# Transformer decoder layer: top-k causal attention, gated experts, ternary quantised feed-forward layer

A Trainium2 kernel in raw Bass, and a series of changes to it. Each change is traced through the code, then its result is given.

The kernel handles 16 batch entries as 8 units of two and runs them through a software pipeline of 32 slots per iteration. `build_schedule` puts each step into a slot with an offset `off`; iteration u runs a step for unit u - off, and each engine walks its own steps in slot order, within a slot in the order of the `put` calls. TensorE works through score, projection and expert matmuls, with most small products sharing the bank `ps_misc`, which `take_misc` hands from one PE user to the next. ScalarE, VectorE and GpSimd copy, select, normalise and sum, and the sync engine issues all loads and stores. Only counting semaphores order one engine against another, and the first iterations also prepare the expert weights in two staging buffers.

## The inputs

The reference program's inputs, by name, type and shape:

~~~text
x: float32 [16, 128, 256]
ctx_512: float32 [16, 128, 128]
itok_BxS2xS_0_7: int32 [16, 128, 128]
L0_attn_Wq: float32 [256, 256]
L0_attn_bq: float32 [256]
L0_attn_Wk: float32 [256, 256]
L0_attn_bk: float32 [256]
L0_attn_Wv: float32 [256, 256]
L0_attn_bv: float32 [256]
L0_attn_Wo: float32 [256, 256]
L0_attn_bo: float32 [256]
L0_xattn_proj_in: float32 [8, 512, 256]
L0_xattn_proj_out: float32 [8, 256, 512]
L0_ffn_weight: float32 [256, 256]
~~~

## The kernel

This version passes the check below. Parts that the changes do not touch are left out, as marked.

~~~python
from contextlib import ExitStack
import concourse.bass as bass
from concourse import mybir
ALU = mybir.AluOpType
ACT = mybir.ActivationFunctionType
AX_X = mybir.AxisListType.X
F32 = mybir.dt.float32
BF16 = mybir.dt.bfloat16
F16 = mybir.dt.float16
I32 = mybir.dt.int32
P = 128
BATCH, SEQ, D = 16, 128, 256
HEADS = 16
DH = D // HEADS
TOPK = 32
EXPERTS, HIDDEN = 8, 512
CD = D // P
CH = HIDDEN // P
UB = 2
UT = UB * SEQ
UNITS = BATCH // UB
HG = P // DH
GROUPS = HEADS // HG
TILES = UB * GROUPS
QB = P // HG
BLOCKS = SEQ // QB
FREE_BLOCKS = TOPK // QB
HALF = BLOCKS // 2
VW = DH + 1
SCALE = DH ** -0.5
EPS = 1e-5
MASKED = -1e30
TAKEN = -3e38
ROUND = 1.5 * 2.0 ** 23
QPOS, QNEG = 7, 8
RING_STEPS = 2 * EXPERTS
STAGED = 2
EXPONENT = 1 << 23
def block_at(j):
    return QB * j * (j + 1) // 2
def prob_at(j):
    return 64 * j if j < HALF else 64 * HALF + P * (j - HALF)
S_COLS = block_at(BLOCKS)
P_COLS = prob_at(BLOCKS)
SEL_FROM = prob_at(FREE_BLOCKS)
ROUNDS = TOPK // 8
STAGES = 2 * ROUNDS - 1
SEL_GROUP = (BLOCKS - FREE_BLOCKS) // 2
SEL_STEPS = 2 * STAGES
def expert_steps():
    steps = [("L1", 0, 0), ("L1", 0, 1)]
    for e in range(1, EXPERTS):
        steps += [("L1", e, 0), ("L2", e - 1, 0), ("L1", e, 1), ("L2", e - 1, 1)]
    return steps + [("L2", EXPERTS - 1, 0), ("L2", EXPERTS - 1, 1)]
SLOTS = 4 * EXPERTS
LAG = 11
PREP_SLOTS = 6
def build_schedule(iteration):
    steps = expert_steps()
    at = [[] for _ in range(SLOTS + 4)]
    def put(slot, engine, name, off, *args):
        at[slot].append((engine, name, off, args))
    for s in range(SLOTS):
        kind, e, i = steps[(s - LAG) % SLOTS]
        put(s, "pe", kind, 1 if s >= LAG else 2, e, i)
        if kind == "L1":
            put(s, "act", "relu", 1 if s >= LAG else 2, e, i)
            put(s, "pool", "h_low", 1 if s >= LAG else 2, e, i)
        kind, e, i = steps[(s - LAG - 2) % SLOTS]
        if kind == "L2":
            put(s, "dve", "gated_sum", 1 if s >= LAG + 2 else 2, e, i)
    for k in range(TILES):
        b = 8 * k
        put(b, "dve", "first_max", 0, k)
        put(b + 1, "act", "exp", 0, k)
        for r in range(STAGES):
            put(b + 1 + r // 2, "dve", "select", 0, k, r)
        put(b + 5, "dve", "keep", 0, k)
        n, s = (k + 1, b + 1) if k < TILES - 1 else (0, b + 2)
        put(s, "pe", "scores", 0 if k < TILES - 1 else -1, n)
        put(s + 1, "act", "copy_scores", 0 if k < TILES - 1 else -1, n)
        off, b = (0, b + 8) if k < TILES - 1 else (1, 0)
        b -= 1 if off == 0 else 0
        for half in range(2):
            put(b + half, "pe", "turn_probs", off, k, half)
            put(b + half, "act", "copy_probs", off, k, half)
        put(b + 3, "pe", "attend", off, k)
        put(b + 3, "dve", "normalise", off, k)
    put(0, "sp", "load_ctx", 1)
    put(0, "sp", "load_x", 1)
    put(4, "pe", "v", 0)
    put(4, "act", "copy_v", 0)
    put(5, "sp", "load_xt", -1)
    put(3, "pool", "x_plus_bo", 1)
    put(5, "pe", "turn_o", 1)
    put(5, "act", "copy_ot", 1)
    put(6, "pe", "out_proj", 1)
    put(6, "dve", "ln1_stats", 1)
    put(6, "pool", "rstd", 1, 0)
    put(7, "dve", "ln1_apply", 1)
    put(8, "pe", "turn_x1", 1)
    put(8, "act", "x1t_high", 1)
    put(8, "dve", "x1t_low", 1)
    put(9, "dve", "gate_sums", 1)
    put(13, "dve", "gate_scale", 1)
    put(13, "dve", "ln2_stats", 2)
    put(13, "pool", "rstd", 2, 1)
    put(15, "dve", "ln2_apply", 2)
    put(16, "pe", "turn_x2", 2)
    put(16, "act", "x2t_high", 2)
    put(16, "dve", "x2t_low", 2)
    put(17, "pe", "hadamard", 2)
    put(17, "dve", "quantise", 2)
    put(18, "act", "to_q4", 2)
    put(20, "pe", "turn_q4", 2)
    put(20, "act", "copy_q4t", 2)
    put(21, "pe", "ffn", 2)
    put(22, "dve", "ln3_stats", 2)
    put(22, "pool", "rstd", 2, 2)
    put(23, "dve", "ln3_apply", 2)
    put(23, "sp", "store", 2)
    put(19, "pe", "q", -1)
    put(19, "act", "copy_q", -1)
    put(22, "pe", "k", -1)
    put(22, "act", "copy_k", -1)
    for k in range(TILES):
        put(22 + k, "pool", "spread_q", -1, k)
    for e in range(EXPERTS):
        it, slot = divmod(PREP_SLOTS * e, SLOTS)
        if it == iteration:
            put(slot, "sp", "load_w", it, e)
            put(slot, "act", "w_squares", it, e)
            put(slot + 1, "pe", "w_sum", it, e)
            put(slot + 1, "dve", "w_scale", it, e)
            put(slot + 2, "act", "w_high", it, e)
            put(slot + 2, "dve", "w1_low", it, e)
            put(slot + 2, "pool", "w2_low", it, e)
    if iteration == 0:
        put(4, "act", "ffn_abs", 0)
        put(5, "pe", "ffn_sum", 0)
        put(6, "dve", "ffn_ternary", 0)
    return [x for slot in at for x in slot]
SCHEDULE = build_schedule(None)
FIRST_SCHEDULES = {0: build_schedule(0), 1: build_schedule(1)}
FIRST_LOOP, LAST_LOOP = 2, UNITS - 2
ITERATIONS = UNITS + 2
def decoder_layer(nc, x, xt, ctx_w, itok, wqt, bq, wkt, bk, wvt, bv, wot, bo, w1t, w2t, ffnt,
                  c_ident, c_hadamard, c_causal, c_heads, out):
    with ExitStack() as stack:
        def sb(name, shape, dt=F32):
            return stack.enter_context(nc.sbuf_tensor(name, shape, dt))
        def sem(name):
            return stack.enter_context(nc.semaphore(name))
        def bank(name):
            return stack.enter_context(nc.psum_tensor(name, [P, 512], F32))
        wq_sb, wk_sb, wv_sb, wo_sb = (sb(n, [P, CD, D]) for n in ("wq_sb", "wk_sb", "wv_sb", "wo_sb"))
        bq_sb, bk_sb, bv_sb = (sb(n, [P, CD]) for n in ("bq_sb", "bk_sb", "bv_sb"))
        bo_sb = sb("bo_sb", [P, D])
        w1_hi, w1_lo = (sb(n, [P, EXPERTS, CD, HIDDEN], F16) for n in ("w1_hi", "w1_lo"))
        w2_hi, w2_lo = (sb(n, [P, EXPERTS, CH, D], F16) for n in ("w2_hi", "w2_lo"))
        w1_raw = sb("w1_raw", [P, STAGED, CD, HIDDEN])
        w2_raw = sb("w2_raw", [P, STAGED, CH, D])
        w_sq = sb("w_sq", [P, EXPERTS, 2])
        w_ms = sb("w_ms", [P, EXPERTS, 2])
        w_half = sb("w_half", [P, EXPERTS, 2], I32)
        w_pow = sb("w_pow", [P, EXPERTS, 2])
        w_inv = sb("w_inv", [P, EXPERTS, 2])
        w_undo = sb("w_undo", [P, EXPERTS])
        had_sb = sb("had_sb", [P, CD, D])
# ... lines 170 to 260 left out
        MISC = {
# ... lines 262 to 267 left out
        }
        def walk(engine, step, eng):
            def iteration(u, inside):
                for e, name, off, args in (SCHEDULE if inside else FIRST_SCHEDULES.get(u, SCHEDULE)):
                    if e == engine and (inside or 0 <= u - off < UNITS):
                        step(name, u - off, off, *args)
            for u in range(-1, FIRST_LOOP):
                iteration(u, False)
            with eng.Fori(FIRST_LOOP, LAST_LOOP + 1) as u:
                iteration(u, True)
            for u in range(LAST_LOOP + 1, ITERATIONS):
                iteration(u, False)
        def wait(eng, s, value):
            if not isinstance(value, int) or value > 0:
                eng.wait_ge(s, value)
        block = stack.enter_context(nc.Block())
        @block.sync
        def _(sp):
            def rows(a):
                return a.rearrange("(c p) n -> p c n", p=P)
            def load_xt(v):
                wait(sp, v_ready, v)
                sp.dma_start(xt_sb[:, :, :], rows(xt)[:, :, bass.ds(v * UT, UT)]).then_inc(s_xt, 16)
            def step(name, v, off, *args):
                if name == "load_xt":
                    if not isinstance(v, int) or v > 0:
                        load_xt(v)
                elif name == "load_x":
                    wait(sp, xb_ready, v)
                    sp.dma_start(x_sb[:, :, :], x.rearrange("b s d -> s b d")[:, bass.ds(v * UB, UB), :])\
                        .then_inc(s_x, 16)
                elif name == "load_ctx":
                    wait(sp, gate_summed, v)
                    sp.dma_start(ctx_sb[:, :, :], ctx_w.rearrange("b s k -> s b k")[:, bass.ds(v * UB, UB), :])\
                        .then_inc(s_ctx, 16)
                    sp.dma_start(itok_sb[:, :, :], itok.rearrange("b s k -> s b k")[:, bass.ds(v * UB, UB), :])\
                        .then_inc(s_ctx, 16)
                elif name == "load_w":
                    e, = args
                    wait(sp, w1_low_ready, e - STAGED + 1)
                    wait(sp, w2_low_ready, e - STAGED + 1)
                    sp.dma_start(w1_raw[:, e % STAGED, :, :], rows(w1t[e])).then_inc(w_loaded[e % STAGED], 16)
                    sp.dma_start(w2_raw[:, e % STAGED, :, :], rows(w2t[e])).then_inc(w_loaded[e % STAGED], 16)
                elif name == "store":
                    sp.wait_ge(out_ready, v + 1)
                    sp.dma_start(out.rearrange("b s d -> s b d")[:, bass.ds(v * UB, UB), :], out_sb[:, :, :])\
                        .then_inc(s_store, 16)
            sp.dma_start(wq_sb[:, :, :], rows(wqt)).then_inc(s_qk, 16)
            load_xt(0)
            sp.dma_start(wk_sb[:, :, :], rows(wkt)).then_inc(s_qk, 16)
            for dst, src in ((bq_sb, bq), (bk_sb, bk), (head_mask, c_heads), (causal, c_causal), (ident, c_ident)):
                sp.dma_start(dst[:, :], src[:, :]).then_inc(s_const, 16)
            sp.dma_start(wv_sb[:, :, :], rows(wvt)).then_inc(s_vo, 16)
            sp.dma_start(ffn_sb[:, :, :], rows(ffnt)).then_inc(s_ffnw, 16)
            sp.dma_start(had_sb[:, :, :], rows(c_hadamard)).then_inc(s_ffnw, 16)
            sp.dma_start(wo_sb[:, :, :], rows(wot)).then_inc(s_vo, 16)
            sp.dma_start(bv_sb[:, :], bv[:, :]).then_inc(s_vo, 16)
            sp.dma_start(bo_sb[:, :], bo.rearrange("(a n) -> a n", a=1).broadcast_to([P, D])).then_inc(s_vo, 16)
            walk("sp", step, sp)
            sp.wait_ge(s_store, 16 * UNITS)
        CONSTS = 5 * 16
        @block.gpsimd
        def _(pool):
            nc.gpsimd.memset(minus_half[:, :], -0.5)
            nc.gpsimd.memset(ones[:, :], 1.0)
            nc.gpsimd.memset(v_sb[:, :, DH:VW], 1.0)
            nc.gpsimd.memset(pt_sb[:, :, :, :, :], 0.0).then_inc(pool_const, 1)
            pool.wait_ge(s_const, CONSTS)
            def step(name, v, off, *args):
                if name == "spread_q":
                    k, = args
                    b, g = divmod(k, GROUPS)
                    pool.wait_ge(q_copied, v + 1)
                    wait(pool, s_ready, 2 * (TILES * (v - 1) + k) + 2)
                    q_in = qt_sb[:, g, b * SEQ:(b + 1) * SEQ].rearrange("p (j a q) -> p j a q", a=1, q=QB)
                    nc.gpsimd.tensor_tensor(
                        q_spread[:, k, :, :, :], q_in.broadcast_to([P, BLOCKS, HG, QB]),
                        head_mask[:, :].rearrange("p (a h c) -> p a h c", a=1, c=1).broadcast_to([P, BLOCKS, HG, QB]),
                        ALU.mult).then_inc(spread_ready, 1)
                elif name == "x_plus_bo":
                    pool.wait_ge(s_x, 16 * (v + 1))
                    if isinstance(v, int) and v == 0:
                        pool.wait_ge(s_vo, 64)
                    wait(pool, t1_ready, v)
                    for b in range(UB):
                        last = nc.gpsimd.tensor_tensor(xb_sb[:, b, :], x_sb[:, b, :], bo_sb[:, :], ALU.add)
                    last.then_inc(xb_ready, 1)
                elif name == "h_low":
                    e, z = args
                    i = RING_STEPS * v + 2 * e + z
                    pool.wait_ge(relu_done, 2 * i + 2)
                    wait(pool, l2_done, RING_STEPS * v + 2 * e - 2)
                    nc.gpsimd.tensor_tensor(h_lo[:, e % 2, 2 * z:2 * z + 2, :], h_raw[:, z, :, :],
                                            h_hi[:, e % 2, 2 * z:2 * z + 2, :], ALU.subtract)\
                        .then_inc(h_low_done, 1)
                elif name == "w2_low":
                    e, = args
                    raw, hi = w2_raw[:, e % STAGED, :, :], w2_hi[:, e, :, :]
                    pool.wait_ge(w_high_ready, e + 1)
                    nc.gpsimd.tensor_scalar(raw, raw, w_pow[:, e, 1:2], 1.0, ALU.mult, ALU.mult)\
                        .then_inc(w_low_step, 1)
                    pool.wait_ge(w_low_step, e + 1)
                    nc.gpsimd.tensor_tensor(w2_lo[:, e, :, :], raw, hi, ALU.subtract).then_inc(w2_low_ready, 1)
                elif name == "rstd":
                    i, = args
                    pool.wait_ge(stat_step[i], 2 * (v + 1))
                    pool.sem_inc(pool_held, 1)
                    nc.gpsimd.tensor_scalar(var_eps[:, i, :], meanvar[:, i, :, 1], EPS, None, ALU.add)\
                        .then_inc(eps_added[i], 1)
                    pool.wait_ge(eps_added[i], v + 1)
                    nc.gpsimd.tensor_tensor(rstd[:, i, :], var_eps[:, i, :], minus_half[:, :], ALU.pow)\
                        .then_inc(rstd_ready[i], 1)
            walk("pool", step, pool)
        @block.scalar
        def _(act):
            act.wait_ge(s_const, CONSTS)
            act.activation(ident_h[:, :], ident[:, :], ACT.Copy)
            act.activation(causal_h[:, :], causal[:, :], ACT.Copy).then_inc(cast_done, 1)
            def step(name, v, off, *args):
                n = TILES * v + args[0] if name in ("exp", "copy_scores", "copy_probs") else None
                if name == "copy_q" or name == "copy_k":
# ... lines 389 to 391 left out
                    if name == "copy_q":
                        wait(act, spread_ready, TILES * v)
                    for g in range(GROUPS):
                        last = act.activation(dst[:, g, :], ps_misc[:, g * UT:(g + 1) * UT], ACT.Identity,
# ... lines 396 to 401 left out
                elif name == "copy_scores":
                    k, = args
                    wait(act, p_ready, n - 1)
                    act.wait_ge(s_ready, 2 * n + 1)
                    act.activation(s_sb[:, k % 2, block_at(HALF):S_COLS], ps_hi[:, 0:S_COLS - block_at(HALF)],
# ... lines 407 to 410 left out
                elif name == "exp":
                    k, = args
                    act.wait_ge(nmax_ready, n + 1)
                    wait(act, p_ready, n - 1)
                    wait(act, pt_ready, 2 * n - 2)
                    for j in range(BLOCKS):
                        m = QB * (j + 1)
# ... lines 418 to 422 left out
                elif name == "copy_probs":
                    k, half = args
                    rows = P if half else P // 2
                    act.wait_ge(pt_ready, 2 * n + half + 1)
                    wait(act, pv_ready, n - 1)
                    act.activation(
                        pt_sb[0:rows, k % 2, :, HALF * half:HALF * (half + 1), :].rearrange("p h j q -> p j h q"),
# ... lines 430 to 445 left out
                elif name == "relu":
                    e, z = args
                    i = RING_STEPS * v + 2 * e + z
                    act.wait_ge(l1_done, i + 1)
                    wait(act, l2_done, RING_STEPS * v + 2 * e - 2)
                    act.activation(h_hi[:, e % 2, 2 * z:2 * z + 2, :],
                                   ps_z[z][:, :].rearrange("p (c t) -> p c t", c=2), ACT.Relu)\
                        .then_inc(relu_done, 1)
                    wait(act, h_low_done, i - 1)
                    act.activation(h_raw[:, z, :, :],
                                   ps_z[z][:, :].rearrange("p (c t) -> p c t", c=2), ACT.Relu)\
# ... lines 457 to 461 left out
                elif name == "w_squares":
# ... lines 463 to 466 left out
                    act.activation(w2_hi[:, e, :, :], w2_raw[:, e % STAGED, :, :], ACT.Square,
                                   accum_out=w_sq[:, e, 1:2]).then_inc(w_squared, 1)
                elif name == "w_high":
                    e, = args
# ... lines 471 to 484 left out
        def _(pe):
            misc_before = [None]
            def take_misc(name, v, off, k=0):
                if misc_before[0] is not None:
                    s, per_unit, count, v0, off0, k0 = misc_before[0]
                    if not isinstance(v, int) and isinstance(v0, int):
                        v0 = v + (off - off0 - 1)
                    elif isinstance(v, int) and not isinstance(v0, int):
                        v0 = LAST_LOOP - off0
                    pe.wait_ge(s, v0 * per_unit + count(k0))
                misc_before[0] = (*MISC[name], v, off, k)
            def project(w, ready):
                for g in range(GROUPS):
                    for c in range(CD):
                        last = pe.matmul(ps_misc[:, g * UT:(g + 1) * UT], w[:, c, g * P:(g + 1) * P],
                                         xt_sb[:, c, :], start=c == 0, stop=c == CD - 1)
                last.then_inc(ready, 1)
            def rows_by(lhs_parts, rhs, ready):
                terms = [(lhs, c) for c in range(CD) for lhs in lhs_parts]
                for b in range(UB):
                    for n, (lhs, c) in enumerate(terms):
                        last = pe.matmul(ps_misc[:, b * D:(b + 1) * D], lhs[:, c, b * SEQ:(b + 1) * SEQ],
                                         rhs[:, c, :], start=n == 0, stop=n == len(terms) - 1)
                last.then_inc(ready, 1)
            def turn(src, idn, ready, dst):
                for c in range(CD):
                    for b in range(UB):
                        last = pe.transpose(dst[:, c * UT + b * SEQ:c * UT + (b + 1) * SEQ],
                                            src[:, b, c * P:(c + 1) * P], idn[:, :])
                last.then_inc(ready, 1)
            def step(name, v, off, *args):
                if name in MISC:
                    take_misc(name, v, off, *args)
# ... lines 518 to 532 left out
                elif name == "scores":
# ... lines 534 to 540 left out
                    for half, ps in ((1, ps_hi), (0, ps_lo)):
                        wait(pe, s_copied, 2 * n - half)
                        base, end = block_at(HALF * half), block_at(HALF * (half + 1))
                        pe.matmul(ps[:, 0:end - base], ident_h[:, :], causal_h[:, base:end], start=True, stop=True,
# ... lines 545 to 552 left out
                elif name == "turn_probs":
                    k, half = args
                    n = TILES * v + k
                    pe.wait_ge(p_ready, n + 1)
                    wait(pe, pt_copied, 2 * n + half)
                    for i in range(HALF):
                        at = prob_at(HALF * half + i)
# ... lines 560 to 571 left out
                elif name == "turn_o":
                    pe.wait_ge(o_ready, TILES * (v + 1))
                    turn(o_sb, ident, ot_ready, ps_misc)
                elif name == "out_proj":
# ... lines 576 to 580 left out
                elif name == "L1":
# ... lines 582 to 585 left out
                    if off == 2 or isinstance(v, int):
                        pe.wait_ge(w1_low_ready, e + 1)
                    wait(pe, relu_done, 2 * i - 2)
                    for d in range(2):
                        at = (2 * z + d) * P
# ... lines 591 to 596 left out
                elif name == "L2":
# ... lines 598 to 601 left out
                    pe.wait_ge(h_low_done, RING_STEPS * v + 2 * e + 2)
                    wait(pe, acc_done, i - 1)
                    if isinstance(v, int) and v == 0 and e == 0:
                        pe.wait_ge(*((w_step, 3 * EXPERTS - 2), (ffn_prep, 1))[b])
                    terms = [(h, w, c) for c in range(CH) for h, w in ((h_lo, w2_hi), (h_hi, w2_lo), (h_hi, w2_hi))]
                    for n, (h, w, c) in enumerate(terms):
                        last = pe.matmul(ps_o[b][:, 0:D], h[:, e % 2, c, b * SEQ:(b + 1) * SEQ], w[:, e, c, :],
                                         start=n == 0, stop=n == len(terms) - 1)
                    last.then_inc(l2_done, 1)
                elif name == "w_sum":
                    e, = args
                    pe.wait_ge(w_squared, e + 1)
                    wait(pe, w_step, 3 * e - 2)
                    pe.matmul(ps_o[0][:, 0:2], ones[:, :], w_sq[:, e, :], start=True, stop=True)\
                        .then_inc(w_summed, 1)
# ... lines 617 to 633 left out
        def _(dve):
            V = nc.vector
            def layernorm_stats(i, src, v):
                for b in range(UB):
                    last = V.bn_stats(stats[:, i, b, :], src[:, b, :])
                last.then_inc(stat_step[i], 1)
                dve.wait_ge(stat_step[i], 2 * v + 1)
                dve.sem_inc(dve_held, 1)
                for b in range(UB):
                    last = V.bn_aggr(meanvar[:, i, b, :], stats[:, i, b, :])
                last.then_inc(stat_step[i], 1)
            def layernorm_apply(i, dst, src, v, ready):
                dve.wait_ge(rstd_ready[i], v + 1)
                for b in range(UB):
                    last = V.tensor_scalar(dst[:, b, :], src[:, b, :], meanvar[:, i, b, 0:1], rstd[:, i, b:b + 1],
                                           ALU.subtract, ALU.mult)
                last.then_inc(ready, 1)
            def step(name, v, off, *args):
                if name == "first_max":
                    k, = args
                    n = TILES * v + k
                    dve.wait_ge(s_copied, 2 * n + 2)
                    wait(dve, e_ready, n - 1)
                    dve.sem_inc(dve_held, 1)
                    for j in range(BLOCKS):
# ... lines 659 to 663 left out
                elif name == "select":
                    k, r = args
                    n = TILES * v + k
                    if r == 0:
                        wait(dve, p_ready, n)
                    for i, j in enumerate(range(FREE_BLOCKS, BLOCKS)):
                        m = QB * (j + 1)
# ... lines 671 to 684 left out
                elif name == "keep":
                    k, = args
                    n = TILES * v + k
                    dve.wait_ge(e_ready, n + 1)
                    dve.wait_ge(sel_step, SEL_STEPS * (n + 1))
                    wait(dve, pt_ready, 2 * n - 2)
                    V.scalar_tensor_tensor(p_sb[:, k % 2, SEL_FROM:P_COLS], taken[:, SEL_FROM:P_COLS], TAKEN,
                                           e_sb[:, k % 2, SEL_FROM:P_COLS], ALU.is_equal, ALU.mult)\
                        .then_inc(p_ready, 1)
                elif name == "normalise":
                    k, = args
                    n = TILES * v + k
                    b, g = divmod(k, GROUPS)
                    dve.wait_ge(pv_ready, n + 1)
                    wait(dve, ot_ready, v)
                    pv = ps_misc[:, 0:HG * VW].rearrange("p (h c) -> p h c", c=VW)
                    V.reciprocal(rsum[:, :], pv[:, :, DH]).then_inc(rsum_ready, 1)
                    dve.wait_ge(rsum_ready, n + 1)
                    V.tensor_tensor(o_sb[:, b, g * P:(g + 1) * P].rearrange("p (h c) -> p h c", c=DH),
                                    pv[:, :, 0:DH],
                                    rsum[:, :].rearrange("p (h a) -> p h a", a=1).broadcast_to([P, HG, DH]),
                                    ALU.mult).then_inc(o_ready, 1)
                elif name == "ln1_stats":
                    dve.wait_ge(y_ready, v + 1)
                    dve.wait_ge(xb_ready, v + 1)
                    V.tensor_tensor(t1[:, :, :], ps_misc[:, :].rearrange("p (b n) -> p b n", b=UB),
                                    xb_sb[:, :, :], ALU.add).then_inc(t1_ready, 1)
                    dve.wait_ge(t1_ready, v + 1)
                    layernorm_stats(0, t1, v)
                elif name == "ln1_apply":
                    layernorm_apply(0, x1, t1, v, x1_ready)
                elif name == "gate_sums":
                    dve.wait_ge(s_ctx, 32 * (v + 1))
                    for b in range(UB):
                        for e in range(EXPERTS):
                            last = V.scalar_tensor_tensor(gate_part[:, b, e, :], itok_sb[:, b, :], float(e),
                                                          ctx_sb[:, b, :], ALU.is_equal, ALU.mult,
                                                          accum_out=gate_raw[:, b, e:e + 1])
                    last.then_inc(gate_summed, 1)
                elif name == "gate_scale":
                    dve.wait_ge(gate_summed, v + 1)
                    dve.wait_ge(w_undo_step, 2)
                    wait(dve, acc_done, RING_STEPS * v)
                    undo = w_undo[:, :].rearrange("p (b e) -> p b e", b=1).broadcast_to([P, UB, EXPERTS])
                    V.tensor_tensor(gate[:, :, :], gate_raw[:, :, :], undo, ALU.mult).then_inc(gate_ready, 1)
                elif name in ("x1t_low", "x2t_low"):
                    high, hi, lo, done = ((x1t_high, x1t_hi, x1t_lo, x1t_low) if name == "x1t_low"
                                          else (x2t_high, x2t_hi, x2t_lo, x2t_low))
                    dve.wait_ge(high, v + 1)
                    V.tensor_tensor(lo[:, :, :], ps_misc[:, :].rearrange("p (c t) -> p c t", c=CD), hi[:, :, :],
                                    ALU.subtract).then_inc(done, 1)
                elif name == "ffn_ternary":
                    dve.wait_ge(ffn_sum, 1)
                    V.tensor_scalar(wscale[:, :], ps_o[1][:, 0:D], 1.0 / D, 1e-5, ALU.mult, ALU.max)\
                        .then_inc(ffn_prep, 1)
                    dve.wait_ge(ffn_prep, 1)
                    for c in range(CD):
                        V.scalar_tensor_tensor(tmp_a[:, c, :], wscale[:, :], 0.5, ffn_sb[:, c, :], ALU.mult,
                                               ALU.is_lt)
                        last = V.scalar_tensor_tensor(tmp_b[:, c, :], wscale[:, :], -0.5, ffn_sb[:, c, :], ALU.mult,
                                                      ALU.is_gt)
                    last.then_inc(ffn_prep, 1)
                    dve.wait_ge(ffn_prep, 2)
                    V.tensor_tensor(tern_sb[:, :, :], tmp_a[:, :, :], tmp_b[:, :, :], ALU.subtract)\
                        .then_inc(ffn_prep, 1)
                elif name == "w1_low":
                    e, = args
                    dve.wait_ge(w_high_ready, e + 1)
                    for c in range(CD):
                        last = V.scalar_tensor_tensor(w1_lo[:, e, c, :], w1_raw[:, e % STAGED, c, :],
                                                      w_pow[:, e, 0:1], w1_hi[:, e, c, :], ALU.mult, ALU.subtract)
                    last.then_inc(w1_low_ready, 1)
                elif name == "w_scale":
                    e, = args
                    dve.wait_ge(w_summed, e + 1)
                    V.tensor_scalar(w_ms[:, e, :], ps_o[0][:, 0:2], 1.0 / (HIDDEN * D), 1e-36, ALU.mult, ALU.max)\
                        .then_inc(w_step, 1)
                    dve.wait_ge(w_step, 3 * e + 1)
                    V.tensor_scalar(w_half[:, e, :], w_ms[:, e, :].bitcast(I32), 24, None, ALU.logical_shift_right)\
                        .then_inc(w_step, 1)
                    dve.wait_ge(w_step, 3 * e + 2)
                    V.tensor_scalar(w_pow[:, e, :].bitcast(I32), w_half[:, e, :], -float(EXPONENT),
                                    190.0 * EXPONENT, ALU.mult, ALU.add).then_inc(w_step, 1)
                    if e == EXPERTS - 1:
                        dve.wait_ge(w_step, 3 * EXPERTS)
                        V.tensor_scalar(w_inv[:, :, :].bitcast(I32), w_pow[:, :, :].bitcast(I32), -1.0,
                                        254.0 * EXPONENT, ALU.mult, ALU.add).then_inc(w_undo_step, 1)
                        dve.wait_ge(w_undo_step, 1)
                        V.tensor_tensor(w_undo[:, :], w_inv[:, :, 0], w_inv[:, :, 1], ALU.mult)\
                            .then_inc(w_undo_step, 1)
                elif name == "gated_sum":
                    e, b = args
                    i = RING_STEPS * v + 2 * e + b
                    dve.wait_ge(l2_done, i + 1)
                    if e == 0:
                        dve.wait_ge(gate_ready, v + 1)
                        wait(dve, x2_ready, v)
                    else:
                        dve.wait_ge(acc_done, i - 1)
                    prev = x1 if e == 0 else acc
                    V.scalar_tensor_tensor(acc[:, b, :], ps_o[b][:, 0:D], gate[:, b, e:e + 1], prev[:, b, :],
                                           ALU.mult, ALU.add).then_inc(acc_done, 1)
                elif name == "ln2_stats":
                    dve.wait_ge(acc_done, RING_STEPS * (v + 1))
                    layernorm_stats(1, acc, v)
                elif name == "ln2_apply":
                    layernorm_apply(1, x2, acc, v, x2_ready)
                elif name == "quantise":
                    dve.wait_ge(xh_ready, v + 1)
# ... lines 794 to 796 left out
                    dve.wait_ge(quant_step, 4 * v + 1)
                    V.tensor_scalar(xscale[:, :], amax[:, :], 1e-5, 1.0 / QPOS, ALU.max, ALU.mult)\
                        .then_inc(quant_step, 1)
                    dve.wait_ge(quant_step, 4 * v + 2)
                    V.reciprocal(xscale_inv[:, :], xscale[:, :]).then_inc(inv_ready, 1)
                    dve.wait_ge(inv_ready, v + 1)
                    for b in range(UB):
                        last = V.tensor_scalar(rounded[:, b, :], xh[:, b, :], xscale_inv[:, b:b + 1], ROUND,
                                               ALU.mult, ALU.add)
                    last.then_inc(quant_step, 1)
                    dve.wait_ge(quant_step, 4 * v + 3)
                    V.tensor_scalar(clipped[:, :, :], rounded[:, :, :], ROUND - QNEG, ROUND + QPOS, ALU.max,
                                    ALU.min).then_inc(quant_step, 1)
                elif name == "ln3_stats":
                    dve.wait_ge(f_ready, v + 1)
                    for b in range(UB):
                        last = V.scalar_tensor_tensor(f_sb[:, b, :], ps_misc[:, b * D:(b + 1) * D],
                                                      xscale[:, b:b + 1], wscale[:, :], ALU.mult, ALU.mult)
                    last.then_inc(f_scaled, 1)
                    dve.wait_ge(f_scaled, v + 1)
                    V.tensor_tensor(t3[:, :, :], f_sb[:, :, :], x2[:, :, :], ALU.add).then_inc(t3_ready, 1)
                    dve.wait_ge(t3_ready, v + 1)
                    layernorm_stats(2, t3, v)
                elif name == "ln3_apply":
                    wait(dve, s_store, 16 * v)
                    layernorm_apply(2, out_sb, t3, v, out_ready)
            for b in (taken, e_sb, p_sb):
                last = V.memset(b[:], 0.0)
            last.then_inc(zeroed, 1)
            dve.wait_ge(zeroed, 1)
            walk("dve", step, dve)
_INPUTS = ["x", "xt", "ctx_w", "itok", "wqt", "bq", "wkt", "bk", "wvt", "bv", "wot", "bo", "w1t", "w2t", "ffnt",
           "c_ident", "c_hadamard", "c_causal", "c_heads"]
def kernel(x, ctx_512, itok_BxS2xS_0_7, L0_attn_Wq, L0_attn_bq, L0_attn_Wk, L0_attn_bk, L0_attn_Wv, L0_attn_bv,
           L0_attn_Wo, L0_attn_bo, L0_xattn_proj_in, L0_xattn_proj_out, L0_ffn_weight):
    import numpy as np
    import concourse.bacc as bacc
    from concourse import mybir as mb
    from concourse.bass_utils import run_bass_kernel_spmd
    had = np.array([[1.0]])
    while had.shape[0] < D:
        had = np.block([[had, had], [had, -had]])
    def by_chunk(bias):
        return np.asarray(bias).reshape(CD, P).T
# ... lines 841 to 857 left out
    args = [nc.dram_tensor(n, a.shape, mb.dt.from_np(a.dtype), kind="ExternalInput").ap() for n, a in arrays.items()]
    out = nc.dram_tensor("out", (BATCH, SEQ, D), mb.dt.float32, kind="ExternalOutput").ap()
# ... lines 860 to 863 left out
~~~

## The check

Each version is built for the chip and then run in the instruction-level simulator with its race detector on. The run must end, and the outputs must be finite and agree with the reference within bounds. A version can fail by a data race (a PSUM bank conflict among them), a semaphore race, a deadlock, NaN or inf, wrong values, a read of memory that it has not written, or a refusal by the build. The simulator fills memory that was never written with NaN and refuses most reads of bytes that still belong to an earlier tile.

## Change 1, to the kernel above

~~~diff
--- before.py
+++ after.py
@@ -101,7 +101,8 @@
     put(8, "pe", "turn_x1", 1)
     put(8, "act", "x1t_high", 1)
     put(8, "dve", "x1t_low", 1)
-    put(9, "dve", "gate_sums", 1)
+    for b in range(UB):
+        put(4 + b, "dve", "gate_sums", 1, b)
     put(13, "dve", "gate_scale", 1)
     put(13, "dve", "ln2_stats", 2)
     put(13, "pool", "rstd", 2, 1)
@@ -297,7 +298,7 @@
                     sp.dma_start(x_sb[:, :, :], x.rearrange("b s d -> s b d")[:, bass.ds(v * UB, UB), :])\
                         .then_inc(s_x, 16)
                 elif name == "load_ctx":
-                    wait(sp, gate_summed, v)
+                    wait(sp, gate_summed, UB * v)
                     sp.dma_start(ctx_sb[:, :, :], ctx_w.rearrange("b s k -> s b k")[:, bass.ds(v * UB, UB), :])\
                         .then_inc(s_ctx, 16)
                     sp.dma_start(itok_sb[:, :, :], itok.rearrange("b s k -> s b k")[:, bass.ds(v * UB, UB), :])\
@@ -323,8 +324,9 @@
             sp.dma_start(wo_sb[:, :, :], rows(wot)).then_inc(s_vo, 16)
             sp.dma_start(bv_sb[:, :], bv[:, :]).then_inc(s_vo, 16)
             sp.dma_start(bo_sb[:, :], bo.rearrange("(a n) -> a n", a=1).broadcast_to([P, D])).then_inc(s_vo, 16)
+            sp.sem_inc(s_store, 16)
             walk("sp", step, sp)
-            sp.wait_ge(s_store, 16 * UNITS)
+            sp.wait_ge(s_store, 16 * (UNITS + 1))
         CONSTS = 5 * 16
         @block.gpsimd
         def _(pool):
@@ -714,15 +716,15 @@
                 elif name == "ln1_apply":
                     layernorm_apply(0, x1, t1, v, x1_ready)
                 elif name == "gate_sums":
+                    b, = args
                     dve.wait_ge(s_ctx, 32 * (v + 1))
-                    for b in range(UB):
-                        for e in range(EXPERTS):
-                            last = V.scalar_tensor_tensor(gate_part[:, b, e, :], itok_sb[:, b, :], float(e),
-                                                          ctx_sb[:, b, :], ALU.is_equal, ALU.mult,
-                                                          accum_out=gate_raw[:, b, e:e + 1])
+                    for e in range(EXPERTS):
+                        last = V.scalar_tensor_tensor(gate_part[:, b, e, :], itok_sb[:, b, :], float(e),
+                                                      ctx_sb[:, b, :], ALU.is_equal, ALU.mult,
+                                                      accum_out=gate_raw[:, b, e:e + 1])
                     last.then_inc(gate_summed, 1)
                 elif name == "gate_scale":
-                    dve.wait_ge(gate_summed, v + 1)
+                    dve.wait_ge(gate_summed, UB * (v + 1))
                     dve.wait_ge(w_undo_step, 2)
                     wait(dve, acc_done, RING_STEPS * v)
                     undo = w_undo[:, :].rearrange("p (b e) -> p b e", b=1).broadcast_to([P, UB, EXPERTS])
@@ -818,7 +820,7 @@
                     dve.wait_ge(t3_ready, v + 1)
                     layernorm_stats(2, t3, v)
                 elif name == "ln3_apply":
-                    wait(dve, s_store, 16 * v)
+                    dve.wait_ge(s_store, 16 * (v + 1))
                     layernorm_apply(2, out_sb, t3, v, out_ready)
             for b in (taken, e_sb, p_sb):
                 last = V.memset(b[:], 0.0)
~~~

The change splits gate_sums into one step per batch entry at earlier slots, makes gate_summed count UB per unit, and raises s_store by 16 up front with every wait on it shifted to match. Two things are to be checked: whether s_store may stand at 16 before the first store DMA counts on it, and whether load_ctx overwrites ctx_sb and itok_sb only after both gate_sums steps have read them.

`sp.sem_inc(s_store, 16)` precedes `walk("sp", step, sp)`, and every store is issued inside that walk. The Trainium skill's page "DMA: Bandwidth & Descriptors" lists 0 at first DMA use as a rule; the mechanism it gives is +1 writes that add up to 16 per DMA. Here the offset is a whole 16, raised first on the issuing queue, and both waits carry it: 16 * (v + 1) is 16 plus v stores, and 16 * 9 = 144 is 16 plus 8. Store v needs `out_ready` from `ln3_apply` of v, which has already waited for store v - 1, so one store is in flight and partial counts cannot mix.

`gate_sums` now runs at slots 4 and 5, and each step's eighth operation adds 1 to `gate_summed`. VectorE's queue is a strict FIFO, so 2v is reached only after both steps of unit v - 1. `load_ctx` of unit v waits for `UB * v` = 2v before either DMA, and `gate_scale` waits for 2(v + 1), its own unit's two steps. `gate_sums` needs loads issued at slot 0 of its iteration, so no circle forms.

Verdict: it passes the check.

Result: the version passed the check.

## Change 2, on top of change 1

~~~diff
--- before.py
+++ after.py
@@ -85,7 +85,7 @@
             put(b + half, "pe", "turn_probs", off, k, half)
             put(b + half, "act", "copy_probs", off, k, half)
         put(b + 3, "pe", "attend", off, k)
-        put(b + 3, "dve", "normalise", off, k)
+        put(b + (5 if off == 0 else 4), "dve", "normalise", off, k)
     put(0, "sp", "load_ctx", 1)
     put(0, "sp", "load_x", 1)
     put(4, "pe", "v", 0)
@@ -103,7 +103,7 @@
     put(8, "dve", "x1t_low", 1)
     for b in range(UB):
         put(4 + b, "dve", "gate_sums", 1, b)
-    put(13, "dve", "gate_scale", 1)
+    put(15, "dve", "gate_scale", 1)
     put(13, "dve", "ln2_stats", 2)
     put(13, "pool", "rstd", 2, 1)
     put(15, "dve", "ln2_apply", 2)
@@ -127,15 +127,12 @@
     for k in range(TILES):
         put(22 + k, "pool", "spread_q", -1, k)
     for e in range(EXPERTS):
-        it, slot = divmod(PREP_SLOTS * e, SLOTS)
-        if it == iteration:
-            put(slot, "sp", "load_w", it, e)
-            put(slot, "act", "w_squares", it, e)
-            put(slot + 1, "pe", "w_sum", it, e)
-            put(slot + 1, "dve", "w_scale", it, e)
-            put(slot + 2, "act", "w_high", it, e)
-            put(slot + 2, "dve", "w1_low", it, e)
-            put(slot + 2, "pool", "w2_low", it, e)
+        for engine, name, after in (("sp", "load_w", 0), ("act", "w_squares", 0), ("pe", "w_sum", 2),
+                                    ("dve", "w_scale", 3), ("act", "w_high", 3), ("dve", "w1_low", 5),
+                                    ("pool", "w2_low", 5)):
+            it, slot = divmod(PREP_SLOTS * e + after, SLOTS)
+            if it == iteration:
+                put(slot, engine, name, it, e)
     if iteration == 0:
         put(4, "act", "ffn_abs", 0)
         put(5, "pe", "ffn_sum", 0)
~~~

The change places normalise one or two slots later and gate_scale two slots later, and spreads each expert's weight-preparation steps over more slots, across iterations where needed. Two things are to be checked: whether every w_scale has read ps_o[0] and w_undo_step has reached 2 before L2 and gate_scale need them, and whether normalise frees ps_misc without waiting on PE work queued behind its next user.

Expert 7's `w_scale` falls at 6 * 7 + 3 = 45, which is iteration 1, slot 13. `L2` of unit 0, expert 0, entry 0 is step 3 of the list, at slot 14 of iteration 1, and waits for `w_step` 3 * 8 - 2 = 22. The first operation of that `w_scale`, which reads `ps_o[0]`, brings 3 * 7 + 1 = 22. The same step raises `w_undo_step` to 2; `gate_scale` follows on DVE at slot 15, ahead of `gated_sum` at 16. Both needs are met.

`attend` stays at slots 10, 18, 26 and 3; `normalise` moves to 12, 20, 28 and 4. The close case is tile 1: PE stops at `q`, slot 19, until DVE's slot 20. Ahead of that `normalise`, `gated_sum` needs `L2` of slot 18 and `quantise` needs `hadamard` of 17. In iteration 0, `w_scale` at 3, 9 and 15 needs `w_sum` at 2, 8 and 14; expert 3's pair sits at 20 and 21, with `w_scale` behind `normalise`. For tile 3, `v` at slot 4 waits for `normalise` there, after `w_sum` of expert 5 at slot 0.

Verdict: it passes the check.

Result: the version passed the check.

## Change 3, on top of change 1

~~~diff
--- before.py
+++ after.py
@@ -76,7 +76,7 @@
         for r in range(STAGES):
             put(b + 1 + r // 2, "dve", "select", 0, k, r)
         put(b + 5, "dve", "keep", 0, k)
-        n, s = (k + 1, b + 1) if k < TILES - 1 else (0, b + 2)
+        n, s = (k + 1 if k < TILES - 1 else 0), b + 4
         put(s, "pe", "scores", 0 if k < TILES - 1 else -1, n)
         put(s + 1, "act", "copy_scores", 0 if k < TILES - 1 else -1, n)
         off, b = (0, b + 8) if k < TILES - 1 else (1, 0)
@@ -85,7 +85,7 @@
             put(b + half, "pe", "turn_probs", off, k, half)
             put(b + half, "act", "copy_probs", off, k, half)
         put(b + 3, "pe", "attend", off, k)
-        put(b + 3, "dve", "normalise", off, k)
+        put(b + (5 if off == 0 else 4), "dve", "normalise", off, k)
     put(0, "sp", "load_ctx", 1)
     put(0, "sp", "load_x", 1)
     put(4, "pe", "v", 0)
@@ -103,7 +103,7 @@
     put(8, "dve", "x1t_low", 1)
     for b in range(UB):
         put(4 + b, "dve", "gate_sums", 1, b)
-    put(13, "dve", "gate_scale", 1)
+    put(15, "dve", "gate_scale", 1)
     put(13, "dve", "ln2_stats", 2)
     put(13, "pool", "rstd", 2, 1)
     put(15, "dve", "ln2_apply", 2)
~~~

The change moves scores and copy_scores later for every tile, places normalise one or two slots later, and moves gate_scale from slot 13 to 15. Two things are to be checked: whether scores for a unit's last tile has read the old keys before copy_k overwrites them, and whether the later normalise releases ps_misc to its next PE user without a cycle of waits.

`scores` of a unit's last tile now stands at slot 16 + 4 = 20, and `k` of the next unit at slot 22, both on PE. TensorE completes matmuls in program order, and `copy_k` copies the product that `k` leaves in `ps_misc`, so the old keys have been read before they are overwritten.

In iteration 0, `attend` of tile 1 uses `ps_misc` at slot 18. The next user is `q` of unit 1 at slot 19, and `take_misc` holds it until `normalise` of tile 1 has read `pv` and raised `o_ready` to 2. That `normalise` now stands at DVE slot 15 + 5 = 20.

Expert 3's preparation starts at slot 18, so `w_sum` and `w_scale` both land at slot 19. On PE, `w_sum` is put after `q`. On DVE, `w_scale` waits for `w_summed` 4 before slot 20 begins. So PE stands at `q` with `o_ready` at 1, `w_sum` of expert 3 queued behind it; DVE stands at `w_scale` with `w_summed` at 3, `normalise` queued behind it. Each holds what the other needs, and neither moves again.

Verdict: it deadlocks.

Result: the version deadlocked.

~~~text
DeadlockException: Deadlock detected!
simulate(): machine quiescent with 12 timeline(s) still parked — deadlock:
  Core 0: DVE waits for PE, PE waits for DVE.
  The program has branches, so an instruction said to be still to come may never run.
  Core 0: DVE is stuck at I-4758 (TensorScalarPtr, kernel.py:762): w_summed (Sem107) is 3 and must be >= 4. PE I-1697 (Matmult, kernel.py:617) would add 1, but comes 6 instructions after I-1690, where PE is stuck; 4 more instructions would add to it.
  Core 0: PE is stuck at I-1690 (EventSemaphore, just before kernel.py:501): o_ready (Sem159) is 1 and must be >= 2. DVE I-4766 (TensorTensor, kernel.py:705) would add 1, but comes 4 instructions after I-4758, where DVE is stuck; 14 more instructions would add to it.
[cut]
~~~

## Change 4, to the kernel above

~~~diff
--- before.py
+++ after.py
@@ -775,7 +775,7 @@
                 elif name == "gated_sum":
                     e, b = args
                     i = RING_STEPS * v + 2 * e + b
-                    dve.wait_ge(l2_done, i + 1)
+                    dve.wait_ge(l2_done, i - b + 2)
                     if e == 0:
                         dve.wait_ge(gate_ready, v + 1)
                         wait(dve, x2_ready, v)
~~~

The change makes gated_sum for either batch entry wait until l2_done counts both L2 steps of its expert. Two things are to be checked: whether PE can reach and finish the second L2 of an expert without needing acc_done or other DVE work behind the first gated_sum, and whether i - b + 2 equals the count after that second L2 for every expert and unit.

`L2` for entry 1 waits for `acc_done` at i - 1, and with i = 16v + 2e + 1 that is 16v + 2e: every `gated_sum` through expert e - 1, none of expert e. For e below 7, `L2` of entry 1 is the first PE step of slot 4e + 16 (modulo 32), and `gated_sum` of entry 0 is the first DVE step of that slot. PE work ahead of it needs DVE only from earlier slots: `q` at 19 needs `normalise` at 18, `k` at 22 needs `ln3_stats` at 22, `v` comes after the `L2` of slot 4. For unit 0, `ffn_prep` 1 dates from iteration 0. For e = 7, `L2` of entry 1 is at slot 10 and the first `gated_sum` at 11. PE finishes the second `L2` without DVE work from behind that `gated_sum`.

Each `L2` adds one to `l2_done`, in the order (0, 0), (0, 1), (1, 0) up to (7, 1), 16 per unit. After the second of expert e the count is 16v + 2e + 2. `i - b + 2` gives 16v + 2e + 2 for both entries. It is never below the former i + 1, so no read loses its order.

Verdict: it passes the check.

Result: the version passed the check.

## Change 5, to the kernel above

~~~diff
--- before.py
+++ after.py
@@ -323,8 +323,9 @@
             sp.dma_start(wo_sb[:, :, :], rows(wot)).then_inc(s_vo, 16)
             sp.dma_start(bv_sb[:, :], bv[:, :]).then_inc(s_vo, 16)
             sp.dma_start(bo_sb[:, :], bo.rearrange("(a n) -> a n", a=1).broadcast_to([P, D])).then_inc(s_vo, 16)
+            sp.sem_inc(s_store, 16)
             walk("sp", step, sp)
-            sp.wait_ge(s_store, 16 * UNITS)
+            sp.wait_ge(s_store, 16 * (UNITS + 1))
         CONSTS = 5 * 16
         @block.gpsimd
         def _(pool):
@@ -818,7 +819,7 @@
                     dve.wait_ge(t3_ready, v + 1)
                     layernorm_stats(2, t3, v)
                 elif name == "ln3_apply":
-                    wait(dve, s_store, 16 * v)
+                    dve.wait_ge(s_store, 16 * (v + 1))
                     layernorm_apply(2, out_sb, t3, v, out_ready)
             for b in (taken, e_sb, p_sb):
                 last = V.memset(b[:], 0.0)
~~~

The change has the sync engine raise s_store by 16 before its walk and shifts the final wait and the ln3_apply wait up by 16, the latter now issued for every unit. Two things are to be checked: whether s_store may be raised by sp.sem_inc before store DMAs count on it, and whether 16 * (v + 1) means the previous unit's store has finished reading out_sb.

The DMAs ahead of the walk carry no waits, since `load_xt(0)` calls `wait` with 0, which issues nothing. The sync engine therefore reaches `sp.sem_inc(s_store, 16)` unhindered, before the first store in the walk. The Trainium skill's page "DMA: Bandwidth & Descriptors" lists 0 at first DMA use as a rule, but the mechanism it gives is +1 writes, so each store adds its 16 onto whatever count stands; the later stores have always added onto a non-zero one. The raise is a whole 16, and the closing wait, 16 * 9 = 144, is the offset plus 8 stores. For unit 0, `ln3_apply` waits for 16, which the raise alone supplies, so nothing is blocked at the start.

`layernorm_apply` writes `out_sb`, and the store of the unit before reads it. At unit v the earlier stores number v, so 16 * (v + 1) is 16 plus 16v: all of them complete, data landed and so source read. Store v is issued only after `out_ready` reaches v + 1, which follows this wait, so no newer store can fill an older one's count. Store v - 1 stands one iteration earlier on the sync engine, and its one wait is for `out_ready` from `ln3_apply` of v - 1.

Verdict: it passes the check.

Result: the version passed the check.

## Change 6, on top of change 2

~~~diff
--- before.py
+++ after.py
@@ -76,7 +76,7 @@
         for r in range(STAGES):
             put(b + 1 + r // 2, "dve", "select", 0, k, r)
         put(b + 5, "dve", "keep", 0, k)
-        n, s = (k + 1, b + 1) if k < TILES - 1 else (0, b + 2)
+        n, s = (k + 1 if k < TILES - 1 else 0), b + 4
         put(s, "pe", "scores", 0 if k < TILES - 1 else -1, n)
         put(s + 1, "act", "copy_scores", 0 if k < TILES - 1 else -1, n)
         off, b = (0, b + 8) if k < TILES - 1 else (1, 0)
~~~

The change moves scores to slot b + 4 and copy_scores to the slot after it for every tile, including the first tile of the next unit. Two things are to be checked: whether copy_scores completes s_copied for each tile's first_max without a cycle among PE, ACT and DVE, and whether scores for a unit's last tile has read the old keys before copy_k overwrites them.

`scores` now stands at slots 4, 12, 20 and 28, `copy_scores` at 5, 13, 21 and 29, and `first_max` at 8, 16, 24 and slot 0 of the next iteration. Before writing its banks, `scores` waits for `s_copied` of the preceding tile, copied seven slots earlier. `copy_scores` waits for `p_ready` at n - 1, given by a `keep` eight slots earlier. The tightest approach is slot 20: PE must pass `q` at 19, which waits for `normalise` of tile 1 at DVE slot 20, and that needs `attend` at 18. DVE reaches it before `first_max` at 24. At slot 4, `scores` is put before `v`. Every other link runs to work of the same or an earlier slot, so no circle closes.

The last tile's `scores` is at slot 20 and `k` of the next unit at 22. The Trainium skill's page "TensorE: Matmul & The Clock Gate" states that matmuls start and end in program order. `copy_k` copies the product of `k`, so the old keys have been read by then. The next unit's first `scores`, at slot 28, follows `copy_k` at 22 and `spread_q` of its tile at 22.

Verdict: it passes the check.

Result: the version passed the check.

## Change 7, on top of change 2

~~~diff
--- before.py
+++ after.py
@@ -76,7 +76,7 @@
         for r in range(STAGES):
             put(b + 1 + r // 2, "dve", "select", 0, k, r)
         put(b + 5, "dve", "keep", 0, k)
-        n, s = (k + 1, b + 1) if k < TILES - 1 else (0, b + 2)
+        n, s = (k + 1 if k < TILES - 1 else 0), b + 4
         put(s, "pe", "scores", 0 if k < TILES - 1 else -1, n)
         put(s + 1, "act", "copy_scores", 0 if k < TILES - 1 else -1, n)
         off, b = (0, b + 8) if k < TILES - 1 else (1, 0)
@@ -85,7 +85,7 @@
             put(b + half, "pe", "turn_probs", off, k, half)
             put(b + half, "act", "copy_probs", off, k, half)
         put(b + 3, "pe", "attend", off, k)
-        put(b + (5 if off == 0 else 4), "dve", "normalise", off, k)
+        put(b + 3, "dve", "normalise", off, k)
     put(0, "sp", "load_ctx", 1)
     put(0, "sp", "load_x", 1)
     put(4, "pe", "v", 0)
~~~

The change moves scores to slot b + 4 and copy_scores to the slot after it for every tile, and returns normalise to slot b + 3 beside attend. Two things are to be checked: whether DVE can wait for pv_ready at that slot without PE needing later DVE work to reach attend, and whether scores for a unit's last tile has read the old keys before copy_k overwrites them.

`attend` and `normalise` share slots 10, 18, 26 and 3. At slot 10 PE first runs `L2` of expert 7, entry 1, which needs `acc_done` 16v + 14: `gated_sum` of expert 6, put ahead of `normalise` in DVE's slot 10. `ps_misc` was last used by `turn_x1`, read at slot 8. At 18 the `L2` needs `gated_sum` of slot 16, and `hadamard` is consumed by `quantise` at 17. At 26 the `L2` needs `gated_sum` of 24, and `k` is emptied by `copy_k` on ACT. At 3 the bank needs `normalise` of slot 26. `turn_probs` needs `keep` at 5, 13, 21 and 29. All of this precedes the waiting `normalise` on DVE, and the moved `scores` follows `attend` by a slot or more, so `pv_ready` arrives.

The last tile's `scores` is at slot 16 + 4 = 20, and `k` of the next unit at 22 on the same engine. Matmuls complete in program order, and `copy_k` takes what `k` produced, so it overwrites keys already read. The next unit's first `scores` waits until slot 28, after `copy_k`.

Verdict: it passes the check.

Result: the version passed the check.
